# A change to a kernel

A Trainium2 kernel in Tile. Each change is traced through the code before it is run; then its result is given, and at the end why.

## The kernel

This version passes the check below.

~~~python
from contextlib import ExitStack
import concourse.bass as bass
import concourse.tile as tile
from concourse import mybir
from concourse._compat import with_exitstack
from concourse.masks import make_identity
F32 = mybir.dt.float32
F16 = mybir.dt.float16
I32 = mybir.dt.int32
U32 = mybir.dt.uint32
AF = mybir.ActivationFunctionType
ALU = mybir.AluOpType
AX = mybir.AxisListType
P = 128
S = 512
D = 128
NH = 8
C = 64
NC = S // C
NJ = S // P
NQ = S - (C - 1)
HID = 512
NE = 8
HG = 4
TCK = dict(schedule_with_timeline_sim=True)
PR = {}
from contextlib import nullcontext
BG = 0
BUFS = {
    "hf": 1, "v": 7, "vs": 1, "xg": 1, "b4": 1, "we": 2, "hh": 1, "hl": 1, "th0": 1, "th1": 1, "th2": 1, "ga": 1, "xn": 1, "xf": 1,
    "t": 3, "s": 4, "eT": 4, "dT": 3, "e": 2, "d": 2, "wf": 2, "w2": 3, "prod": 1, "gt": 1, "gx": 1, "lr": 1,
}
SAME = {
    "fs": "th0", "f1": "th1", "fy": "th2", "fx": "ga", "ehh": "xh", "ehl": "xl", "eb": "hf",
}
PSUM = {"a": 1, "e": 1, "c": 2, "q": 2, "y": 2}
TAGS = {}
OFF = {
    "p0": 0.0, "pq": 0.1, "a0": 0.3, "a1": 0.5, "a2": 0.6, "pe": 0.8, "pd": 1.5, "px": 2.3, "b0": 2.9, "b1": 3.1, "b2": 3.2, "pv": 3.9,
    "ss": 4.3, "comb": 4.8,
    "pre": -2.0, "l0": 0.4, "l0step": 2.6, "ew": 2.0, "ewstep": 2.0, "slots": 19.5, "scat": 20.0, "scatstep": 0.25,
    "tile": 31.0, "tilestep": 0.6, "fin": 54.0, "finstep": 1.0,
}
@with_exitstack
def kernel_body(ctx: ExitStack, tc: tile.TileContext, a: dict, out: bass.AP, taps=None, stages=3):
    nc = tc.nc
    x_d = a["x"]
    NB = x_d.shape[0]
    G = NB * NJ
    NT = G + NE
    const = ctx.enter_context(tc.tile_pool(name="const", bufs=1))
    dram = ctx.enter_context(tc.tile_pool(name="dram", bufs=1, space=bass.MemoryType.DRAM))
    sm = ctx.enter_context(tc.tile_pool(name="sm", bufs=2))
    wk = ctx.enter_context(tc.tile_pool(name="wk", bufs=2))
    psum = {}
    for tag, n in PSUM.items():
        psum[tag] = ctx.enter_context(tc.tile_pool(name="ps_" + tag, bufs=n, space=bass.MemoryType.PSUM))
    def ps(tag, name):
        tag = TAGS.get(tag, tag)
        return psum[tag].tile([P, 512], F32, tag=tag, name=name)
    def W(tag, shape, dt, name):
        t = SAME.get(tag, tag)
        return wk.tile(shape, dt, tag=t, name=name, bufs=BUFS.get(t, 2))
    def pr(k):
        return tc.high_priority(PR[k]) if k in PR else nullcontext()
    def tap(name, ap):
        if taps is not None:
            taps(nc, name, ap)
    def mm(o, l, r, start, stop):
        nc.tensor.matmul(o, lhsT=l, rhs=r, start=start, stop=stop)
    def mm3(o, wh, wl, rh, rl, start, stop):
        mm(o, wh, rl, start, False)
        mm(o, wh, rh, False, False)
        mm(o, wl, rh, False, stop)
    def load(name, shape, src, pool=const, eng=None):
        t = pool.tile(shape, F32, tag=name, name=name)
        (eng or nc.sync).dma_start(t[:], src)
        return t
    def split_to(hi, lo, src, scale=1.0, hi_on=None, lo_on=None):
        if hi_on in (None, nc.scalar):
            nc.scalar.activation(hi, src, AF.Copy, scale=scale)
        else:
            hi_on.tensor_scalar(hi, src, scale, None, ALU.mult)
        if lo_on is nc.gpsimd:
            nc.gpsimd.tensor_tensor(lo, src, hi, ALU.subtract)
        else:
            nc.vector.scalar_tensor_tensor(lo, src, scale, hi, ALU.mult, ALU.subtract)
    def split(src, shape, name, pool=const, scale=1.0):
        hi = pool.tile(shape, F16, tag=name + "h", name=name + "h")
        lo = pool.tile(shape, F16, tag=name + "l", name=name + "l")
        split_to(hi[:], lo[:], src, scale)
        return hi, lo
    def rsqrt(dst, src, shape, name):
        t = sm.tile(shape, F32, tag="rq", name=f"rq{name}")
        nc.vector.tensor_scalar(t[:].bitcast(I32), src.bitcast(I32), 1, None, ALU.logical_shift_right)
        nc.vector.tensor_scalar(dst.bitcast(I32), t[:].bitcast(I32), -1, 0x5F3759DF, ALU.mult, ALU.add)
        for _ in range(3):
            nc.vector.tensor_tensor(t[:], dst, dst, ALU.mult)
            nc.vector.scalar_tensor_tensor(t[:], t[:], -0.5, src, ALU.mult, ALU.mult)
            nc.vector.scalar_tensor_tensor(dst, t[:], 1.5, dst, ALU.add, ALU.mult)
    tok = lambda v: v.rearrange("(j p) d -> p j d", p=P)
    ident = const.tile([P, P], F32, tag="ident", name="ident")
    make_identity(nc, ident)
    mhalf = const.tile([P, NJ], F32, tag="mhalf", name="mhalf")
    nc.gpsimd.memset(mhalf[:], -0.5)
    ones = const.tile([P, 1], F32, tag="ones", name="ones")
    nc.gpsimd.memset(ones[:], 1.0)
    ones2 = const.tile([2, P], F16, tag="ones2", name="ones2")
    nc.gpsimd.memset(ones2[:], 1.0)
    onesq = const.tile([P, P], F32, tag="onesq", name="onesq")
    nc.gpsimd.memset(onesq[:], 1.0)
    delta = const.tile([P, NH, NJ, NC], F32, tag="delta", name="delta")
    nc.gpsimd.memset(delta[:], 0.0)
    for i in range(NC):
        nc.gpsimd.memset(delta[(i % 2) * C : (i % 2 + 1) * C, :, i // 2, i], 1.0)
    zrow = const.tile([C, D], F32, tag="zrow", name="zrow")
    nc.gpsimd.memset(zrow[:], 0.0)
    ln = const.tile([P, NB, NJ, 4], F32, tag="ln", name="ln")
    xrh = const.tile([P, NB, S], F16, tag="xrh", name="xrh")
    xrl = const.tile([P, NB, S], F16, tag="xrl", name="xrl")
    csum = const.tile([P, NB, NC], F32, tag="csum", name="csum")
    aff = const.tile([P, NE, G], F32, tag="aff", name="aff")
    posi = const.tile([P, G], I32, tag="posi", name="posi")
    alpha = const.tile([P, G], F32, tag="alpha", name="alpha")
    tei = const.tile([1, NT], I32, tag="tei", name="tei")
    wah = {k: const.tile([P, NH, D], F16, tag="h" + k, name="h" + k) for k in ("ka", "qa", "qb", "wv")}
    wal = {k: const.tile([P, NH, D], F16, tag="l" + k, name="l" + k) for k in ("ka", "qa", "qb", "wv")}
    x1_d = dram.tile([NB, S, D], F32, tag="x1_d", name="x1_d")
    x2_d = dram.tile([NB, S, 2 * D], F16, tag="x2_d", name="x2_d")
    s_d = dram.tile([NB, S, D], F32, tag="s_d", name="s_d")
    xslot = dram.tile([NT * P, 2 * D], F16, tag="xslot", name="xslot")
    yslot = dram.tile([NT * P, D], F32, tag="yslot", name="yslot")
    we_d = dram.tile([NE, P, 4 * HID], F16, tag="we_d", name="we_d")
    be_d = dram.tile([NE, 2, HID + D], F16, tag="be_d", name="be_d")
    act = nc.scalar
    xts = {}
    bg = nc.scalar if BG else nc.sync
    def load_x(b):
        xts[b] = W("xt", [P, NJ, D], F32, f"xt{b}")
        bg.dma_start(xts[b][:], tok(x_d[b]))
    load_x(0)
    wabc = W("t", [P, 3, D], F32, "wabc")
    act.dma_start(wabc[:], a["wabcT"].rearrange("k d e -> d k e"))
    babc = load("babc", [P, 3], a["babcT"], const, act)
    w1nn = W("wf", [P, 2, HID], F32, "w1nn")
    w2nn = W("w2", [P, 2, HID], F32, "w2nn")
    w1T, w1n, w2T, w2n = w1nn[:, 0], w1nn[:, 1], w2nn[:, 0], w2nn[:, 1]
    m4 = lambda v: v.rearrange("p (m d) -> p m d", m=4)
    act.dma_start(w1T, a["l0w1T"])
    act.dma_start(m4(w1n), a["l0w1"].rearrange("(m p) d -> p m d", p=P))
    b1 = load("b1", [P, 4], a["l0b1T"])
    nc.sync.dma_start(m4(w2T), a["l0w2T"].rearrange("(m p) d -> p m d", p=P))
    nc.sync.dma_start(w2n, a["l0w2"])
    b2 = load("b2", [P, 1], a["l0b2T"])
    cent = load("cent", [P, NE], a["centT"])
    wkT = W("wf", [P, NH, D], F32, "wkT")[:]
    wqT = W("w2", [P, NH, D], F32, "wqT")[:]
    few = W("xg", [P, 4, D], F32, "few")
    nc.sync.dma_start(wkT, a["wkT"])
    mw0 = few[:, 0]
    nc.sync.dma_start(mw0, a["mw0"])
    gsB = few[:, 2]
    nc.sync.dma_start(gsB, a["gs"].partition_broadcast(P).rearrange("p o d -> p (o d)"))
    gs = load("gs", [P, 1], a["gsT"])
    wv = W("b4", [P, NH, D], F32, "wv")
    nc.sync.dma_start(wv[:], a["wv"].rearrange("p (h d) -> p h d", h=NH))
    mw1 = load("mw1", [P, D], a["mw1"])
    mw1T = few[:, 1]
    nc.sync.dma_start(mw1T, a["mw1T"])
    gr = load("gr", [P, 1], a["grT"])
    grB = few[:, 3]
    nc.sync.dma_start(grB, a["gr"].partition_broadcast(P).rearrange("p o d -> p (o d)"))
    nc.sync.dma_start(wqT, a["wqT"])
    wst = load("wst", [P, NH], a["wstep"])
    wgt = load("wgt", [P, NH], a["wgate"])
    wmd = const.tile([P, 2, NH], F32, tag="wmd", name="wmd")
    nc.sync.dma_start(wmd[:, 0], a["wmom"])
    nc.sync.dma_start(wmd[:, 1], a["wdecay"])
    gam = load("gam", [P, NH], a["gammaT"])
    wc = W("w2", [P, NH, D], F32, "wc")
    nc.sync.dma_start(wc[:], a["wcomb"].rearrange("(h p) d -> p h d", p=P))
    lng = load("lng", [P, NE], a["lngT"])
    lnb = load("lnb", [P, NE], a["lnbT"])
    eb1 = W("eb", [NE, HID], F32, "eb1")
    nc.sync.dma_start(eb1[:], a["eb1"])
    eb2 = const.tile([NE, D], F32, tag="eb2", name="eb2")
    nc.sync.dma_start(eb2[:], a["eb2"])
    stile = load("stile", [1, NT, NE], a["stile"])
    wabh, wabl = split(wabc[:], [P, 3, D], "wabc")
    bhalf = const.tile([P, 3], F32, tag="bhalf", name="bhalf")
    nc.vector.tensor_scalar(bhalf[:], babc[:], 0.5, None, ALU.mult)
    s1 = const.tile([P, HID], F16, tag="s1", name="s1")
    nc.scalar.activation(s1[:], w1T, AF.Sign)
    s2 = const.tile([P, 4, D], F16, tag="s2", name="s2")
    nc.scalar.activation(s2[:], m4(w2T), AF.Sign)
    al1 = const.tile([P, 4], F32, tag="al1", name="al1")
    al2 = const.tile([P, 1], F32, tag="al2", name="al2")
    nc.scalar.activation(w1n, w1n, AF.Abs)
    nc.vector.tensor_reduce(al1[:], m4(w1n), AX.X, ALU.add)
    nc.vector.tensor_scalar(al1[:], al1[:], 1.0 / D, None, ALU.mult)
    nc.scalar.activation(w2n, w2n, AF.Abs)
    nc.vector.tensor_reduce(al2[:], w2n, AX.X, ALU.add)
    nc.vector.tensor_scalar(al2[:], al2[:], 1.0 / HID, None, ALU.mult)
    al2h = const.tile([P, 1], F32, tag="al2h", name="al2h")
    nc.vector.tensor_scalar(al2h[:], al2[:], 0.5, None, ALU.mult)
    b2h = const.tile([P, 1], F32, tag="b2h", name="b2h")
    nc.vector.tensor_scalar(b2h[:], b2[:], 0.5, None, ALU.mult)
    ceh, cel = split(cent[:], [P, NE], "cent", scale=16.0)
    def memory_weights_1():
        nc.gpsimd.tensor_tensor(wkT, wkT, gsB.unsqueeze(1).to_broadcast([P, NH, D]), ALU.mult)
        nc.vector.tensor_scalar(wst[:], wst[:], gs[:], None, ALU.mult)
        nc.vector.tensor_scalar(wgt[:], wgt[:], gr[:], None, ALU.mult)
        nc.vector.tensor_scalar(wmd[:, 0], wmd[:, 0], gs[:], None, ALU.mult)
        nc.vector.tensor_scalar(wmd[:, 1], wmd[:, 1], gs[:], -1.0, ALU.mult, ALU.mult)
        nc.vector.tensor_scalar(gs[:], gs[:], -16.0, None, ALU.mult)
        nc.vector.tensor_scalar(gam[:], gam[:], 1.0, None, ALU.add)
        split_to(wah["wv"][:], wal["wv"][:], wv[:], gs[:])
        nc.gpsimd.tensor_tensor(wqT, wqT, grB.unsqueeze(1).to_broadcast([P, NH, D]), ALU.mult)
        nc.gpsimd.tensor_tensor(wc[:], wc[:], gam[:].unsqueeze(2).to_broadcast([P, NH, D]), ALU.mult)
    def memory_weights_2(key):
        for g in range(2):
            pw = ps("q", f"pw{key}{g}")
            for h4 in range(4):
                h = g * 4 + h4
                l = wkT if key == "ka" else wqT
                r = wkT[:, h] if key == "qa" else mw0
                mm(pw[:, h4 * D : (h4 + 1) * D], l[:, h], r, True, True)
            hv = wah[key][:, g * 4 : g * 4 + 4].rearrange("p h d -> p (h d)")
            lv = wal[key][:, g * 4 : g * 4 + 4].rearrange("p h d -> p (h d)")
            split_to(hv, lv, pw[:], {"ka": 0.5, "qa": 1.0, "qb": 64.0}[key])
    memory_weights_1()
    wch, wcl = split(wc[:], [P, NH, D], "wc", scale=64.0)
    wsth, wstl = split(wst[:], [P, NH], "wst")
    wgth, wgtl = split(wgt[:], [P, NH], "wgt")
    w1eh, w1el = split(mw1[:], [P, D], "w1e", scale=16.0)
    w1dh, w1dl = split(mw1T, [P, D], "w1d", scale=8.0)
    nc.vector.tensor_scalar(mw1[:], mw1[:], 64.0, None, ALU.mult)
    w1vh, w1vl = split(mw1[:], [P, D], "w1v")
    lnm = const.tile([P, NE, NE], F32, tag="lnm", name="lnm")
    nc.gpsimd.memset(lnm[:], 0.0)
    for e in range(NE):
        nc.gpsimd.tensor_copy(lnm[:, e, e : e + 1], lnb[:, e : e + 1])
    nc.gpsimd.tensor_scalar(lng[:], lng[:], 8.0, None, ALU.mult)
    bacc_ = const.tile([NE, HID], F32, tag="bacc", name="bacc")
    nc.vector.tensor_copy(bacc_[:], eb1[:])
    def expert_weights(e):
        wf = W("b4", [P, 2, HID], F32, f"wf{e}")
        bg.dma_start(wf[:, 0], a["ew1"][e])
        bg.dma_start(wf[:, 1].rearrange("p (m d) -> p m d", m=4), a["ew2"][e].rearrange("(m p) d -> p m d", p=P))
        wo = W("we", [P, 4, HID], F16, f"wo{e}")
        split_to(wo[:, 0], wo[:, 1], wf[:, 0], lng[:, e : e + 1])
        split_to(wo[:, 2], wo[:, 3], wf[:, 1], 16.0, lo_on=None)
        bg.dma_start(we_d[e], wo[:].rearrange("p k f -> p (k f)"))
        pb = ps("y", f"pb{e}")
        mm(pb[:NE], lnm[:, e], wf[:, 0], True, True)
        nc.vector.tensor_tensor(bacc_[:], pb[:NE], bacc_[:], ALU.add)
        if e == NE - 1:
            for src, scale, r in ((bacc_, 8.0, slice(0, HID)), (eb2, 128.0, slice(HID, HID + D))):
                bf = W("hf", [NE, HID], F32, f"bf{r.start}")[:, : r.stop - r.start]
                nc.vector.tensor_scalar(bf, src[:], scale, None, ALU.mult)
                bo = W("th2", [NE, 2, HID], F16, f"bo{r.start}")[:, :, : r.stop - r.start]
                split_to(bo[:, 0], bo[:, 1], bf)
                bg.dma_start(be_d[:, :, r], bo)
    def clear_slots():
        zero = W("we", [P, 4, 2 * D], F16, "zero")
        nc.gpsimd.memset(zero[:], 0.0)
        for g in range(0, NT, 4):
            nc.sync.dma_start(xslot[g * P : (g + 4) * P, :].rearrange("(t p) d -> p t d", p=P), zero[:])
    def stats(xt, name):
        st = sm.tile([P, NJ, nc.vector.BN_STATS_DIM], F32, tag="bst", name=f"st{name}")
        mv = sm.tile([P, NJ, 2], F32, tag="bmv", name=f"mv{name}")
        for j in range(NJ):
            nc.vector.bn_stats(st[:, j], xt[:, j])
        for j in range(NJ):
            nc.vector.bn_aggr(mv[:, j], st[:, j])
        return mv
    def layer0(b):
        xt = xts[b]
        mv = stats(xt, f"a{b}")
        rs = sm.tile([P, 2, NJ], F32, tag="brs", name=f"rs{b}")
        nc.gpsimd.tensor_scalar(rs[:, 0], mv[:, :, 1], 1e-5, None, ALU.add)
        nc.gpsimd.tensor_tensor(rs[:, 0], rs[:, 0], mhalf[:], ALU.pow)
        nc.vector.scalar_tensor_tensor(rs[:, 1], mv[:, :, 0], -1.0, rs[:, 0], ALU.mult, ALU.mult)
        xn = W("xn", [P, NJ, D], F32, f"xn{b}")
        for j in range(NJ):
            nc.scalar.activation(xn[:, j], xt[:, j], AF.Identity, bias=rs[:, 1, j : j + 1], scale=rs[:, 0, j : j + 1])
        pt = ps("y", f"pt{b}")
        for j in range(NJ):
            nc.tensor.transpose(pt[:, j * P : (j + 1) * P], xn[:, j], ident[:])
        xh = W("xh", [P, S], F16, f"xh{b}")
        xl = W("xl", [P, S], F16, f"xl{b}")
        split_to(xh[:], xl[:], pt[:])
        yield
        hh = W("hh", [P, 4, S], F16, f"hh{b}")
        hl = W("hl", [P, 4, S], F16, f"hl{b}")
        for m in range(4):
            ph = ps("y", f"ph{b}_{m}")
            mm(ph[:], s1[:, m * P : (m + 1) * P], xh[:], True, False)
            mm(ph[:], s1[:, m * P : (m + 1) * P], xl[:], False, True)
            hf = W("hf", [P, S], F32, f"hf{b}_{m}")
            nc.scalar.activation(hf[:], ph[:], AF.Gelu, bias=b1[:, m : m + 1], scale=al1[:, m : m + 1])
            split_to(hh[:, m], hl[:, m], hf[:], hi_on=nc.vector, lo_on=nc.gpsimd)
            yield
        th = []
        for k in range(3):
            pp = ps("y", f"pp{b}_{k}")
            mm3(pp[:], wabh[:, k], wabl[:, k], xh[:], xl[:], True, True)
            t = W(f"th{k}", [P, S], F32, f"th{b}_{k}")
            if k == 1:
                nc.scalar.activation(t[:], pp[:], AF.Tanh, bias=babc[:, 1:2])
            else:
                nc.scalar.activation(t[:], pp[:], AF.Tanh, bias=bhalf[:, k : k + 1], scale=0.5)
            th.append(t)
            yield
        ga = W("ga", [P, S], F32, f"ga{b}")
        nc.gpsimd.tensor_scalar(ga[:], th[0][:], 0.5, 0.5, ALU.mult, ALU.add)
        nc.vector.scalar_tensor_tensor(th[1][:], th[0][:], 1.0, th[1][:], ALU.subtract, ALU.mult)
        nc.vector.tensor_tensor_scan(ga[:], ga[:], th[1][:], 0.0, ALU.mult, ALU.add)
        nc.vector.scalar_tensor_tensor(ga[:], th[2][:], 1.0, ga[:], ALU.add, ALU.mult)
        yield
        pz = ps("y", f"pz{b}")
        for m in range(4):
            mm(pz[:], s2[:, m], hh[:, m], m == 0, False)
            mm(pz[:], s2[:, m], hl[:, m], False, m == 3)
        z = W("th0", [P, S], F32, f"z{b}")
        nc.scalar.activation(z[:], pz[:], AF.Identity, bias=b2[:], scale=al2[:])
        tz = W("th1", [P, S], F32, f"tz{b}")
        nc.scalar.activation(tz[:], pz[:], AF.Tanh, bias=b2h[:], scale=al2h[:])
        nc.vector.scalar_tensor_tensor(z[:], tz[:], 1.0, z[:], ALU.add, ALU.mult)
        nc.gpsimd.tensor_tensor(z[:], z[:], ga[:], ALU.mult)
        yield
        po = ps("y", f"po{b}")
        for j in range(NJ):
            nc.tensor.transpose(po[:, j * P : (j + 1) * P], z[:, j * P : (j + 1) * P], ident[:])
        xb = xt[:].rearrange("p j d -> p (j d)")
        nc.vector.scalar_tensor_tensor(xb, po[:], -0.125, xb, ALU.mult, ALU.add)
        bg.dma_start(tok(x1_d[b]), xt[:])
        tap(f"x1_{b}", xt[:])
        yield
        mv = stats(xt, f"b{b}")
        va = sm.tile([P, 3, NJ], F32, tag="va", name=f"va{b}")
        rv = sm.tile([P, NJ], F32, tag="rv", name=f"rv{b}")
        rq = sm.tile([P, 3, NJ], F32, tag="rqo", name=f"rqo{b}")
        nc.vector.tensor_scalar(va[:, 0], mv[:, :, 1], 1e-5, None, ALU.add)
        nc.vector.reciprocal(rv[:], va[:, 0])
        nc.vector.tensor_tensor(rv[:], rv[:], mv[:, :, 1], ALU.mult)
        nc.vector.tensor_scalar(va[:, 1], rv[:], 1e-6, None, ALU.add)
        nc.vector.tensor_scalar(va[:, 2], rv[:], 1e-5, None, ALU.add)
        rsqrt(rq[:], va[:], [P, 3, NJ], f"p{b}")
        nc.vector.tensor_copy(ln[:, b, :, 1], rq[:, 0])
        nc.vector.scalar_tensor_tensor(ln[:, b, :, 0], mv[:, :, 0], -1.0, rq[:, 0], ALU.mult, ALU.mult)
        nc.vector.tensor_tensor(ln[:, b, :, 2], rq[:, 1], va[:, 1], ALU.mult)
        rr = sm.tile([P, NJ], F32, tag="rr", name=f"rr{b}")
        nc.vector.tensor_tensor(rr[:], rq[:, 0], rq[:, 1], ALU.mult)
        r3 = sm.tile([P, NJ, 2], F32, tag="r3", name=f"r3{b}")
        nc.vector.tensor_tensor(r3[:, :, 0], rq[:, 0], rq[:, 2], ALU.mult)
        nc.vector.tensor_tensor(r3[:, :, 1], ln[:, b, :, 0], rq[:, 2], ALU.mult)
        xr = W("xn", [P, NJ, D], F32, f"xr{b}")
        xf = W("xf", [P, NJ, D], F32, f"xf{b}")
        for j in range(NJ):
            nc.vector.tensor_scalar(
                xr[:, j], xt[:, j], mv[:, j, 0:1], rr[:, j : j + 1], ALU.subtract, ALU.mult
            )
            nc.scalar.activation(xf[:, j], xt[:, j], AF.Identity, bias=r3[:, j, 1:2], scale=r3[:, j, 0:1])
        xg = W("xg", [P, NJ, 2, D], F16, f"xg{b}")
        split_to(xg[:, :, 0], xg[:, :, 1], xf[:], lo_on=nc.gpsimd)
        bg.dma_start(tok(x2_d[b]), xg[:].rearrange("p j t d -> p j (t d)"))
        yield
        pt = ps("y", f"ptr{b}")
        for j in range(NJ):
            nc.tensor.transpose(pt[:, j * P : (j + 1) * P], xr[:, j], ident[:])
        split_to(xrh[:, b], xrl[:, b], pt[:])
        nc.vector.tensor_reduce(csum[:, b], pt[:].rearrange("p (c k) -> p c k", c=NC), AX.X, ALU.add)
        pa = ps("y", f"pa{b}")
        for j in range(NJ):
            r = slice(j * P, (j + 1) * P)
            mm3(pa[:, j * NE : (j + 1) * NE], xrh[:, b, r], xrl[:, b, r], ceh[:], cel[:], True, True)
        nc.vector.tensor_copy(
            aff[:, :, b * NJ : (b + 1) * NJ].rearrange("p e g -> p g e"),
            pa[:, : NJ * NE].rearrange("p (g e) -> p g e", g=NJ),
        )
    def slots():
        n = NE * G
        big = W("hh", [P, 4, n], F32, "slots0")
        gmask, incf, tot, rk = (big[:, k] for k in range(4))
        big = W("hl", [P, 3, NE, G], F32, "slots1")
        em8, oh, oh16 = (big[:, k] for k in range(3))
        oh16 = oh16.rearrange("p e g -> p (e g)").bitcast(F16)[:, :n]
        inc = incf.rearrange("p (e g) -> p e g", e=NE)
        sq2 = W("xf", [P, 4, P], F32, "slots2")
        upper = sq2[:, 0]
        up16, on16 = (sq2[:, k].bitcast(F16)[:, :P] for k in (1, 2))
        bg.dma_start(em8, a["em8"])
        bg.dma_start(upper, a["upper"])
        bg.dma_start(gmask, a["gmask"])
        nc.gpsimd.tensor_copy(up16, upper)
        nc.gpsimd.memset(on16, 1.0)
        B = lambda name, shape, dt=F32: const.tile(shape, dt, tag=name, name=name)
        amax = B("amax", [P, G])
        nc.vector.tensor_reduce(amax[:], aff[:].rearrange("p e g -> p g e"), AX.X, ALU.max)
        bc = lambda t: t[:].unsqueeze(1).to_broadcast([P, NE, G])
        nc.vector.tensor_tensor(oh, aff[:], bc(amax), ALU.is_equal)
        nc.vector.tensor_tensor(oh, oh, em8, ALU.mult)
        eid = B("eid", [P, G])
        nc.vector.tensor_reduce(eid[:], oh.rearrange("p e g -> p g e"), AX.X, ALU.min)
        nc.vector.tensor_tensor(oh, em8, bc(eid), ALU.is_equal)
        nc.vector.tensor_copy(oh16, oh.rearrange("p e g -> p (e g)"))
        prk = ps("y", "prk")
        mm(prk[:, :n], up16, oh16, True, True)
        nc.vector.tensor_copy(rk, prk[:, :n])
        ptot = ps("y", "ptot")
        mm(ptot[:, :n], on16, oh16, True, True)
        nc.vector.tensor_copy(tot, ptot[:, :n])
        nc.vector.tensor_tensor_scan(incf, gmask, tot, 0.0, ALU.mult, ALU.add)
        npd = B("npd", [P, NE], I32)
        nc.vector.tensor_scalar(npd[:], inc[:, :, G - 1], float(P - 1), None, ALU.add)
        nc.vector.tensor_scalar(npd[:], npd[:], 7, 7, ALU.logical_shift_right, ALU.logical_shift_left)
        npf = B("npf", [P, NE])
        nc.vector.tensor_copy(npf[:], npd[:])
        one8 = B("one8", [P, NE])
        nc.gpsimd.memset(one8[:], 1.0)
        ends = B("ends", [P, NE])
        nc.vector.tensor_tensor_scan(ends[:], one8[:], npf[:], 0.0, ALU.mult, ALU.add)
        nc.vector.tensor_tensor(npf[:], ends[:], npf[:], ALU.subtract)
        nc.vector.tensor_tensor(tot, incf, tot, ALU.subtract)
        nc.vector.tensor_tensor(tot, rk, tot, ALU.add)
        tv = tot.rearrange("p (e g) -> p e g", e=NE)
        nc.vector.tensor_tensor(tv, tv, npf[:].unsqueeze(2).to_broadcast([P, NE, G]), ALU.add)
        nc.vector.tensor_tensor(tv, tv, oh, ALU.mult)
        posf = B("posf", [P, G])
        nc.vector.tensor_reduce(posf[:], tv.rearrange("p e g -> p g e"), AX.X, ALU.add)
        nc.vector.tensor_copy(posi[:], posf[:])
        nc.vector.tensor_tensor(
            stile[:], stile[:], ends[0:1].unsqueeze(1).to_broadcast([1, NT, NE]), ALU.is_ge
        )
        tef = B("tef", [1, NT])
        nc.vector.tensor_reduce(tef[:], stile[:], AX.X, ALU.add)
        nc.vector.tensor_scalar(tei[:], tef[:], float(NE - 1), None, ALU.min)
        nc.vector.tensor_tensor(amax[:], amax[:], ln[:, :, :, 2].rearrange("p b j -> p (b j)"), ALU.mult)
        nc.scalar.activation(alpha[:], amax[:], AF.Tanh, scale=1.0 / 32)
        nc.vector.tensor_scalar(alpha[:], alpha[:], 0.5, 0.5, ALU.mult, ALU.add)
        tap("pos", posi[:])
        tap("tei", tei[:])
    def scatter(b):
        xg = W("xg", [P, NJ, 2 * D], F16, f"xs{b}")
        bg.dma_start(xg[:], tok(x2_d[b]))
        for j in range(NJ):
            g = b * NJ + j
            nc.gpsimd.indirect_dma_start(
                xslot[:, :],
                bass.IndirectOffsetOnAxis(ap=posi[:, g : g + 1].bitcast(U32), axis=0),
                xg[:, j],
                None,
            )
            yield
    def expert_tile(t):
        e = nc.sync.value_load(tei[0:1, t : t + 1], min_val=0, max_val=NE - 1)
        w = W("we", [P, 4, HID], F16, f"we{t}")
        nc.sync.dma_start(w[:].rearrange("p k f -> p (k f)"), we_d[bass.ds(e, 1)].rearrange("o p f -> (o p) f"))
        bb = W("be", [2, HID + D], F16, f"be{t}")
        nc.sync.dma_start(bb[:], be_d[bass.ds(e, 1)].rearrange("o k f -> (o k) f"))
        xs = W("xs", [P, 2, P], F16, f"xs{t}")
        nc.sync.dma_start_transpose(xs[:], xslot[t * P : (t + 1) * P, :])
        yield
        ph = ps("y", f"eh{t}")
        for m in range(4):
            r = slice(m * P, (m + 1) * P)
            mm3(ph[:, r], w[:, 0, r], w[:, 1, r], xs[:, 0], xs[:, 1], True, False)
            mm(ph[:, r], bb[:, r], ones2[:], False, True)
        hh = W("ehh", [P, HID], F16, f"ehh{t}")
        hl = W("ehl", [P, HID], F16, f"ehl{t}")
        nc.scalar.activation(hh[:], ph[:], AF.Relu)
        nc.vector.scalar_tensor_tensor(hl[:], ph[:], 0.0, hh[:], ALU.max, ALU.subtract)
        yield
        py = ps("y", f"ey{t}")[:, :D]
        for m in range(4):
            r = slice(m * P, (m + 1) * P)
            mm3(py, hh[:, r], hl[:, r], w[:, 2, r], w[:, 3, r], m == 0, False)
        mm(py, ones2[:], bb[:, HID:], False, True)
        ys = W("ys", [P, D], F32, f"ys{t}")
        nc.scalar.activation(ys[:], py, AF.Copy, scale=1.0 / 128)
        bg.dma_start(yslot[t * P : (t + 1) * P, :], ys[:])
    def finish(b):
        for i in range(0, NJ, 2):
            js = slice(i, i + 2)
            st = W("fs", [P, 2, D], F32, f"fs{b}_{i}")
            bg.dma_start(st[:], tok(s_d[b])[:, js])
            xo = W("f1", [P, 2, D], F32, f"f1{b}_{i}")
            bg.dma_start(xo[:], tok(x1_d[b])[:, js])
            yt = W("fy", [P, 2, D], F32, f"fy{b}_{i}")
            xn = W("fx", [P, 2, D], F32, f"fx{b}_{i}")
            for k in range(2):
                j = i + k
                g = b * NJ + j
                nc.gpsimd.indirect_dma_start(
                    yt[:, k], None, yslot[:, :], bass.IndirectOffsetOnAxis(ap=posi[:, g : g + 1].bitcast(U32), axis=0)
                )
                nc.scalar.activation(xn[:, k], xo[:, k], AF.Identity, bias=ln[:, b, j, 0:1], scale=ln[:, b, j, 1:2])
                nc.vector.scalar_tensor_tensor(yt[:, k], yt[:, k], alpha[:, g : g + 1], xn[:, k], ALU.mult, ALU.add)
            nc.scalar.activation(xn[:], yt[:], AF.Tanh, scale=0.5)
            nc.vector.scalar_tensor_tensor(yt[:], xn[:], 1.0, yt[:], ALU.add, ALU.mult)
            nc.gpsimd.tensor_tensor(yt[:], yt[:], st[:], ALU.mult)
            nc.gpsimd.tensor_tensor(yt[:], yt[:], xo[:], ALU.add)
            bg.dma_start(tok(out[b])[:, js], yt[:])
            yield
    pre = {}
    def prelude(b):
        xh, xl = xrh[:, b], xrl[:, b]
        prod = W("prod", [P, 2, NH, NC], F32, f"prod{b}")
        nc.vector.tensor_tensor(
            prod[:].rearrange("p k h c -> p (k h) c"),
            wmd[:].rearrange("p k h -> p (k h)").unsqueeze(2).to_broadcast([P, 2 * NH, NC]),
            csum[:, b].unsqueeze(1).to_broadcast([P, 2 * NH, NC]),
            ALU.mult,
        )
        pgt = ps("y", f"pgate{b}")[:, : 2 * NH * NC]
        mm(pgt, onesq[:], prod[:].rearrange("p k h c -> p (k h c)"), True, True)
        gt = W("gt", [P, 2, NH, NC], F32, f"gt{b}")
        nc.scalar.activation(gt[:].rearrange("p k h c -> p (k h c)"), pgt, AF.Tanh, scale=0.5 / C)
        nc.gpsimd.tensor_scalar(gt[:], gt[:], 0.5, 0.5, ALU.mult, ALU.add)
        nc.gpsimd.memset(gt[:, :, :, 0], 0.0)
        yield
        pl = ps("y", f"pl{b}")
        og = W("og", [P, NJ, NH], F32, f"og{b}")
        lr = W("lr", [P, NJ, NH], F32, f"lr{b}")
        nc.gpsimd.memset(og[:], 0.0)
        for k in range(NJ):
            r = slice(k * P, (k + 1) * P)
            mm3(pl[:, k * NH : (k + 1) * NH], xh[:, r], xl[:, r], wsth[:], wstl[:], True, True)
        pgo = pl[:, NJ * NH : 2 * NJ * NH]
        for k in range(NJ):
            n = min(P, NQ - k * P)
            q0 = C - 1 + k * P
            mm3(pgo[:n, k * NH : (k + 1) * NH], xh[:, q0 : q0 + n], xl[:, q0 : q0 + n], wgth[:], wgtl[:], True, True)
        nc.scalar.activation(lr[:].rearrange("p k h -> p (k h)"), pl[:, : NJ * NH], AF.Tanh, scale=0.5)
        nc.vector.tensor_scalar(lr[:], lr[:], 1.0, -0.005, ALU.add, ALU.mult)
        nc.scalar.activation(og[:, :3].rearrange("p k h -> p (k h)"), pgo[:, : 3 * NH], AF.Tanh, scale=0.5)
        nc.scalar.activation(og[: NQ - 3 * P, 3], pgo[: NQ - 3 * P, 3 * NH : 4 * NH], AF.Tanh, scale=0.5)
        nc.vector.tensor_scalar(og[:], og[:], 1.0, 0.25 / 64, ALU.add, ALU.mult)
        yield
        sh = [P, NH, NJ, NC]
        f2 = lambda t: t.rearrange("p h i c -> p (h i c)")
        gx = W("gx", [P, 2, NH * NJ * NC], F32, f"gx{b}")
        g4 = gx[:].rearrange("p k (h i c) -> p k h i c", h=NH, i=NJ)
        for k in range(2):
            nc.gpsimd.tensor_copy(g4[:, k], gt[:, k].unsqueeze(2).to_broadcast(sh))
        wt = W("wt", sh, F32, f"wt{b}")
        nc.vector.tensor_tensor_scan(gx[:, 0], gx[:, 0], delta[:].rearrange("p h i c -> p (h i c)"), 0.0, ALU.mult, ALU.add)
        nc.vector.tensor_tensor_scan(f2(wt[:]), gx[:, 1], gx[:, 0], 0.0, ALU.mult, ALU.add)
        for k in range(NJ):
            nc.gpsimd.tensor_tensor(wt[:, :, k], wt[:, :, k], lr[:, k].unsqueeze(2).to_broadcast([P, NH, NC]), ALU.mult)
        tap(f"wt{b}", wt[:])
        pre[b] = (xh, xl, wt, og)
    groups = {}
    accs = {}
    def group(b, g):
        if (b, g) not in groups:
            if g == 0:
                accs[b] = W("acc", [P, NJ, D], F32, f"acc{b}")
            v = []
            ss = sm.tile([P, NJ, HG], F32, tag="ss", name=f"ss{b}_{g}", bufs=2)
            groups[b, g] = (v, ss)
        return groups[b, g]
    KW = [NQ - P * i for i in range(NJ)]
    KO = [sum(KW[:i]) for i in range(NJ + 1)]
    def weigh(n, w, lh, ll, qh, ql):
        wf = W("wf", [P, KO[NJ]], F32, f"wf{n}")
        w2 = W("w2", [P, 2, KO[NJ]], F16, f"w2{n}")
        for k, bl in enumerate(((0,), (1,), (2, 3))):
            pc = ps("c", f"pc{n}{k}")
            for i in bl:
                o = KO[i] - KO[bl[0]]
                r = slice(i * P, (i + 1) * P)
                mm3(pc[:, o : o + KW[i]], lh[:, r], ll[:, r], qh[:, i * P :], ql[:, i * P :], True, True)
            for i in bl:
                o = KO[i] - KO[bl[0]]
                m = KW[i] - 1
                nc.vector.tensor_tensor(
                    wf[:, KO[i] : KO[i] + m].rearrange("p (c k) -> p c k", k=C),
                    pc[:, o : o + m].rearrange("p (c k) -> p c k", k=C),
                    w[:, i, 2 * i : NC - 1].unsqueeze(2).to_broadcast([P, m // C, C]),
                    ALU.mult,
                )
                nc.vector.tensor_scalar(
                    wf[:, KO[i] + m : KO[i + 1]], pc[:, o + m : o + m + 1], w[:, i, NC - 1 : NC], None, ALU.mult
                )
            r = slice(KO[bl[0]], KO[bl[-1] + 1])
            split_to(w2[:, 0, r], w2[:, 1, r], wf[:, r], lo_on=SC_LO[k])
            yield
        wts[n] = w2
    wts = {}
    SC_LO = [nc.gpsimd, nc.vector, nc.gpsimd]
    def weighted(o, t, w2):
        for i in range(NJ):
            r = slice(KO[i], KO[i + 1])
            mm3(o[:, i * P :], t[:, i], t[:, NJ + i], w2[:, 0, r], w2[:, 1, r], False, i == NJ - 1)
    def attend(b, h):
        xh, xl, wt, og = pre[b]
        n = f"{b}_{h}"
        p0 = ps("a", f"p0_{n}")
        mm3(p0[:], wah["ka"][:, h], wal["ka"][:, h], xh, xl, True, True)
        t = W("t", [P, S], F32, f"t{n}")
        nc.scalar.activation(t[:], p0[:], AF.Tanh)
        sf = W("sf", [P, S], F32, f"sf{n}")
        nc.vector.scalar_tensor_tensor(sf[:], t[:], 1.0, p0[:], ALU.add, ALU.mult)
        s = W("s", [P, 2, S], F16, f"s{n}")
        split_to(s[:, 0], s[:, 1], sf[:], lo_on=nc.gpsimd)
        nc.vector.scalar_tensor_tensor(sf[:], t[:], 1.0, sf[:], ALU.subtract, ALU.mult)
        nc.gpsimd.tensor_tensor(t[:], t[:], sf[:], ALU.subtract)
        yield
        xqh, xql = xh[:, C - 1 :], xl[:, C - 1 :]
        pq = ps("q", f"pq{n}")[:, :NQ]
        mm3(pq, wah["qa"][:, h], wal["qa"][:, h], xqh, xql, True, True)
        q2 = W("qf", [P, 2, NQ], F16, f"qf{n}")
        split_to(q2[:, 0], q2[:, 1], pq, 1.0 / 16)
        yield
        yield from weigh(f"a{n}", wt[:, h], xh, xl, q2[:, 0], q2[:, 1])
        pe = ps("e", f"pe{n}")
        mm3(pe[:], wah["wv"][:, h], wal["wv"][:, h], xh, xl, True, False)
        mm3(pe[:], w1eh[:], w1el[:], s[:, 0], s[:, 1], False, True)
        e = W("e", [P, 2, S], F16, f"e{n}")
        split_to(e[:, 0], e[:, 1], pe[:], 1.0 / 16)
        eT = W("eT", [P, 2 * NJ, D], F16, f"eT{n}")
        nc.sync.dma_start_transpose(eT[:], e[:].rearrange("p t s -> p (t s)"))
        yield
        pd = ps("a", f"pd{n}")
        mm3(pd[:], w1dh[:], w1dl[:], e[:, 0], e[:, 1], True, True)
        nc.vector.scalar_tensor_tensor(t[:], t[:], 1.0, pd[:], ALU.add, ALU.mult)
        d = W("d", [P, 2, S], F16, f"d{n}")
        split_to(d[:, 0], d[:, 1], t[:], lo_on=nc.gpsimd)
        dT = W("dT", [P, 2 * NJ, D], F16, f"dT{n}")
        nc.sync.dma_start_transpose(dT[:], d[:].rearrange("p t s -> p (t s)"))
        yield
        px = ps("q", f"px{n}")[:, :NQ]
        mm3(px, wah["qb"][:, h], wal["qb"][:, h], xqh, xql, True, False)
        weighted(px, dT, wts.pop(f"a{n}"))
        sq = W("sq", [P, NQ], F32, f"sq{n}")
        nc.scalar.activation(sq[:], px, AF.Tanh, scale=1.0 / 128)
        nc.vector.scalar_tensor_tensor(sq[:], sq[:], 1.0, px, ALU.add, ALU.mult)
        s2_ = W("s2", [P, 2, NQ], F16, f"sx{n}")
        split_to(s2_[:, 0], s2_[:, 1], sq[:], lo_on=nc.gpsimd)
        yield
        yield from weigh(f"b{n}", wt[:, h], s[:, 0], s[:, 1], s2_[:, 0], s2_[:, 1])
        v, ss = group(b, h // HG)
        hg = h % HG
        pv = ps("q", f"pv{n}")[:, :NQ]
        mm3(pv, w1vh[:], w1vl[:], s2_[:, 0], s2_[:, 1], True, False)
        weighted(pv, eT, wts.pop(f"b{n}"))
        v2 = W("v", [P, 2, S], F16, f"v{n}")
        nc.gpsimd.memset(v2[:, :, NQ:], 0.0)
        split_to(v2[:, 0, :NQ], v2[:, 1, :NQ], pv, 2.0**-13)
        v.append(v2)
        vT = W("vT", [P, 2, NJ, D], F16, f"vT{n}")
        nc.sync.dma_start_transpose(vT[:].rearrange("p t j d -> p (t j) d"), v2[:].rearrange("p t s -> p (t s)"))
        yield
        vs = W("vs", [P, NJ, D], F32, f"vs{n}")
        nc.gpsimd.tensor_tensor(vs[:], vT[:, 0], vT[:, 1], ALU.add)
        for k in range(NJ):
            nc.scalar.activation(vs[:, k], vs[:, k], AF.Square, accum_out=ss[:, k, hg : hg + 1])
    def combine(b, g):
        og = pre[b][3]
        v, ss = groups[b, g]
        acc = accs[b]
        hs = slice(g * HG, (g + 1) * HG)
        sc = sm.tile([P, NJ, HG], F32, tag="sc", name=f"sc{b}_{g}", bufs=2)
        rq = sm.tile([P, NJ, HG], F32, tag="scq", name=f"scq{b}_{g}", bufs=2)
        nc.vector.tensor_scalar(ss[:], ss[:], 1.0 / D, 1e-6, ALU.mult, ALU.add)
        rsqrt(rq[:], ss[:], [P, NJ, HG], f"c{b}_{g}")
        nc.vector.tensor_tensor(sc[:], og[:, :, hs], rq[:], ALU.mult)
        yield
        for hg in range(HG):
            h = g * HG + hg
            py = ps("y", f"py{b}_{h}").rearrange("p (k d) -> p k d", k=NJ)
            for k in range(NJ):
                m = min(P, NQ - k * P)
                r = slice(k * P, k * P + m)
                mm3(py[:m, k], v[hg][:, 0, r], v[hg][:, 1, r], wch[:, h], wcl[:, h], True, True)
                if h == 0:
                    nc.vector.tensor_scalar(acc[:m, k], py[:m, k], sc[:m, k, hg : hg + 1], None, ALU.mult)
                else:
                    nc.vector.scalar_tensor_tensor(
                        acc[:m, k], py[:m, k], sc[:m, k, hg : hg + 1], acc[:m, k], ALU.mult, ALU.add
                    )
            yield
        if g == NH // HG - 1:
            sv = s_d[b]
            nc.sync.dma_start(sv[: C - 1, :], zrow[: C - 1, :])
            nc.sync.dma_start(sv[C - 1 : C - 1 + 3 * P, :].rearrange("(k p) d -> p k d", p=P), acc[:, :3])
            nc.sync.dma_start(sv[C - 1 + 3 * P :, :], acc[: NQ - 3 * P, 3])
            tap(f"s_{b}", acc[:, :3])
            tap(f"s3_{b}", acc[:65, 3])
    work = []
    def add(t0, dt, f, *args):
        work.append((t0, len(work), dt, f, args))
    def run():
        import heapq
        heapq.heapify(work)
        n = len(work)
        live = {}
        while work:
            t, k, dt, f, args = heapq.heappop(work)
            if f is not None:
                i = 0
                gen = f(*args)
                if gen is None:
                    continue
                t0 = t
            else:
                gen, t0, i = args
            try:
                next(gen)
            except StopIteration:
                continue
            i += 1
            nt = t0 + (dt[i] if isinstance(dt, (list, tuple)) else i * dt)
            heapq.heappush(work, (nt, k, dt, None, (gen, t0, i)))
    o = OFF
    add(-3.0, 0.01, layer0, 0)
    for i, key in enumerate(("ka", "qa", "qb")):
        add(-2.9 + 0.05 * i, 0, memory_weights_2, key)
    stg = [o[k] for k in ("p0", "pq", "a0", "a1", "a2", "pe", "pd", "px", "b0", "b1", "b2", "pv", "ss")]
    for b in range(NB):
        add(NH * b + o["pre"], 0.05, prelude, b)
        for h in range(NH):
            add(NH * b + h, stg, attend, b, h)
        for g in range(NH // HG):
            add(NH * b + g * HG + HG - 1 + o["comb"], [0, 0.2, 0.4, 0.6, 0.8, 1.0], combine, b, g)
        if b:
            add(min(o["l0"] + o["l0step"] * (b - 1), NH * b - 4), o["l0step"] / 13, layer0, b)
            add(min(o["l0"] + o["l0step"] * (b - 1), NH * b - 4) - 1.5, 0, load_x, b)
    last = min(o["slots"], NH * NB)
    shift = last - o["slots"]
    add(-0.5, 0, clear_slots)
    for e in range(NE):
        add(o["ew"] + o["ewstep"] * min(e, (last - o["ew"]) / o["ewstep"] * e / NE), 0, expert_weights, e)
    add(last, 0, slots)
    for b in range(NB):
        add(o["scat"] + shift + NJ * b * o["scatstep"], o["scatstep"], scatter, b)
    for t in range(NT):
        add(o["tile"] + shift + t * o["tilestep"], [0, 0.8, 1.1], expert_tile, t)
    for b in range(NB):
        add(max(o["fin"] + shift + b * o["finstep"], o["tile"] + shift + NT * o["tilestep"] + 1.2, NH * (b + 1) + 5.6), o["finstep"] / 2, finish, b)
    run()
def constants(nb):
    import numpy as np
    f = np.float32
    G = nb * NJ
    em8 = np.broadcast_to((np.arange(NE, dtype=f) - NE)[None, :, None], (P, NE, G))
    upper = np.triu(np.ones((P, P), f), 1)
    gmask = np.ones((P, NE, G), f)
    gmask[:, :, 0] = 0
    stile = np.broadcast_to((np.arange(G + NE, dtype=f) * P)[None, :, None], (1, G + NE, NE))
    return {
        "em8": np.ascontiguousarray(em8),
        "upper": upper,
        "gmask": gmask.reshape(P, NE * G),
        "stile": np.ascontiguousarray(stile),
    }
def host_arrays(i):
    import numpy as np
    f = lambda v: np.ascontiguousarray(v)
    g = {k: np.asarray(v) for k, v in i.items()}
    wkv = g["L1_attn_w_kv"]
    wk, wv = wkv[:, : NH * D], wkv[:, NH * D :]
    per_head_T = lambda w: f(w.reshape(D, NH, D).transpose(2, 1, 0))
    return {
        "x": f(g["L0_attn_inputs"]),
        "wabcT": f(np.stack([g["L0_attn_Wa"].T, g["L0_attn_Wb"].T, g["L0_attn_Wc"].T])),
        "babcT": f(np.stack([g["L0_attn_ba"], g["L0_attn_bb"], g["L0_attn_bc"]], 1)),
        "l0w1": f(g["L0_ffn_w1"]),
        "l0w1T": f(g["L0_ffn_w1"].T),
        "l0b1T": f(g["L0_ffn_b1"].reshape(4, P).T),
        "l0w2": f(g["L0_ffn_w2"]),
        "l0w2T": f(g["L0_ffn_w2"].T),
        "l0b2T": f(g["L0_ffn_b2"].reshape(D, 1)),
        "gs": f(g["L1_attn_store_norm_g"].reshape(1, D)),
        "gr": f(g["L1_attn_retrieve_norm_g"].reshape(1, D)),
        "gsT": f(g["L1_attn_store_norm_g"].reshape(D, 1)),
        "grT": f(g["L1_attn_retrieve_norm_g"].reshape(D, 1)),
        "wkT": per_head_T(wk),
        "wqT": per_head_T(g["L1_attn_w_q"]),
        "wv": f(wv),
        "wstep": f(g["L1_attn_w_step"]),
        "wmom": f(g["L1_attn_w_mom"]),
        "wdecay": f(g["L1_attn_w_decay"]),
        "wgate": f(g["L1_attn_w_gate"]),
        "wcomb": f(g["L1_attn_w_combine"]),
        "gammaT": f(g["L1_attn_mh_gamma"].reshape(NH, D).T),
        "mw0": f(g["L1_attn_mem_w0"]),
        "mw1": f(g["L1_attn_mem_w1"]),
        "mw1T": f(g["L1_attn_mem_w1"].T),
        "centT": f(g["L1_ffn_centroids"].T),
        "lngT": f(g["L1_ffn_ln_g"].T),
        "lnbT": f(g["L1_ffn_ln_b"].T),
        "ew1": f(g["L1_ffn_w1"]),
        "eb1": f(g["L1_ffn_b1"]),
        "ew2": f(g["L1_ffn_w2"]),
        "eb2": f(g["L1_ffn_b2"]),
        **constants(g["L0_attn_inputs"].shape[0]),
    }
def kernel(**inputs):
    import concourse.bacc as bacc
    from concourse.bass_utils import run_bass_kernel_spmd
    arrays = host_arrays(inputs)
    nc = bacc.Bacc("TRN2", target_bir_lowering=False, num_devices=1)
    a = {
        k: nc.dram_tensor(f"in_{k}_dram", v.shape, mybir.dt.from_np(v.dtype), kind="ExternalInput").ap()
        for k, v in arrays.items()
    }
    out = nc.dram_tensor("out_0_dram", arrays["x"].shape, F32, kind="ExternalOutput").ap()
    with tile.TileContext(nc, **TCK) as tc:
        kernel_body(tc, a, out)
    r = run_bass_kernel_spmd(nc, [{f"in_{k}_dram": v for k, v in arrays.items()}], core_ids=[0])
    return r.results[0]["out_0_dram"]
~~~

## The check

Each version is built for the chip and then run in the instruction-level simulator with its race detector on. The run must end, and the outputs must be finite and agree with the reference within bounds. A version can fail by a data race, a semaphore race, a deadlock, NaN or inf, wrong values, a read of memory that it has not written, or a refusal by the build. The simulator fills memory that was never written with NaN and refuses most reads of bytes that still belong to an earlier tile. Tile gives a tile its slot at its first write; tiles of one tag take their slots in the order in which the code first writes them, while other ready work may be reordered; a deadlock over slots is found when the kernel is built.

## Change 1, to the kernel above

~~~diff
--- before.py
+++ after.py
@@ -35,6 +35,7 @@
 }
 PSUM = {"a": 1, "e": 1, "c": 2, "q": 2, "y": 2}
 TAGS = {}
+L0D = [0, 0.4, 0.6, 0.8, 1.0, 1.2, 1.4, 1.6, 1.8, 2.0, 2.5, 2.9, 3.9]
 OFF = {
     "p0": 0.0, "pq": 0.1, "a0": 0.3, "a1": 0.5, "a2": 0.6, "pe": 0.8, "pd": 1.5, "px": 2.3, "b0": 2.9, "b1": 3.1, "b2": 3.2, "pv": 3.9,
     "ss": 4.3, "comb": 4.8,
@@ -379,22 +380,23 @@
             aff[:, :, b * NJ : (b + 1) * NJ].rearrange("p e g -> p g e"),
             pa[:, : NJ * NE].rearrange("p (g e) -> p g e", g=NJ),
         )
+    kept = {}
+    def slot_constants():
+        for k, shape in (("em8", [P, NE, G]), ("upper", [P, P]), ("gmask", [P, NE * G])):
+            kept[k] = load(k, shape, a[k])[:]
+        for k in ("up16", "on16"):
+            kept[k] = const.tile([P, P], F16, tag=k, name=k)[:]
+        nc.gpsimd.tensor_copy(kept["up16"], kept["upper"])
+        nc.gpsimd.memset(kept["on16"], 1.0)
     def slots():
         n = NE * G
-        big = W("hh", [P, 4, n], F32, "slots0")
-        gmask, incf, tot, rk = (big[:, k] for k in range(4))
-        big = W("hl", [P, 3, NE, G], F32, "slots1")
-        em8, oh, oh16 = (big[:, k] for k in range(3))
-        oh16 = oh16.rearrange("p e g -> p (e g)").bitcast(F16)[:, :n]
+        big = W("hh", [P, 2, n], F32, "slots0")
+        incf, tot = (big[:, k] for k in range(2))
+        big = W("hl", [P, 2, n], F32, "slots1")
+        rk, oh = big[:, 0], big[:, 1].rearrange("p (e g) -> p e g", e=NE)
+        oh16 = W("s2", [P, n], F16, "slots2")[:]
         inc = incf.rearrange("p (e g) -> p e g", e=NE)
-        sq2 = W("xf", [P, 4, P], F32, "slots2")
-        upper = sq2[:, 0]
-        up16, on16 = (sq2[:, k].bitcast(F16)[:, :P] for k in (1, 2))
-        bg.dma_start(em8, a["em8"])
-        bg.dma_start(upper, a["upper"])
-        bg.dma_start(gmask, a["gmask"])
-        nc.gpsimd.tensor_copy(up16, upper)
-        nc.gpsimd.memset(on16, 1.0)
+        em8, gmask, up16, on16 = (kept[k] for k in ("em8", "gmask", "up16", "on16"))
         B = lambda name, shape, dt=F32: const.tile(shape, dt, tag=name, name=name)
         amax = B("amax", [P, G])
         nc.vector.tensor_reduce(amax[:], aff[:].rearrange("p e g -> p g e"), AX.X, ALU.max)
@@ -716,6 +718,7 @@
             heapq.heappush(work, (nt, k, dt, None, (gen, t0, i)))
     o = OFF
     add(-3.0, 0.01, layer0, 0)
+    add(-0.4, 0, slot_constants)
     for i, key in enumerate(("ka", "qa", "qb")):
         add(-2.9 + 0.05 * i, 0, memory_weights_2, key)
     stg = [o[k] for k in ("p0", "pq", "a0", "a1", "a2", "pe", "pd", "px", "b0", "b1", "b2", "pv", "ss")]
@@ -726,8 +729,9 @@
         for g in range(NH // HG):
             add(NH * b + g * HG + HG - 1 + o["comb"], [0, 0.2, 0.4, 0.6, 0.8, 1.0], combine, b, g)
         if b:
-            add(min(o["l0"] + o["l0step"] * (b - 1), NH * b - 4), o["l0step"] / 13, layer0, b)
-            add(min(o["l0"] + o["l0step"] * (b - 1), NH * b - 4) - 1.5, 0, load_x, b)
+            t0 = o["l0"] + o["l0step"] * (b - 1)
+            add(t0, L0D, layer0, b)
+            add(t0 - 1.5, 0, load_x, b)
     last = min(o["slots"], NH * NB)
     shift = last - o["slots"]
     add(-0.5, 0, clear_slots)
~~~

### Trace

1. The diff, hunk by hunk.
 - A new list `L0D` holds 13 offsets, 0 to 3.9.
 - `slot_constants()` is added. It creates const tiles `em8`, `upper`, `gmask`, `up16`, `on16`, loads three by DMA, and fills two on GpSimd.
 - `slots()` now uses tag `hh` for `incf, tot`, tag `hl` for `rk, oh`, and tag `s2` for `oh16`. It no longer uses `xf`, and its three DMAs are gone.
 - `add(-0.4, 0, slot_constants)` is added.
 - For `b >= 1`, `layer0` runs at `t0` with delays `L0D` instead of `l0step/13`. The `min(..., NH*b-4)` is dropped, and `load_x` moves with `t0`.

2. Does `L0D` have enough entries? `layer0` yields once after the first split, four times in the `m` loop, three in the `k` loop, then after `ga`, after `z`, after the `x1_d` store and after the `x2_d` store. That makes 12 yields and 13 segments. `run()` indexes `dt[i]` with i from 1 to 12, and `dt[12]` = 3.9 exists, so no index error occurs.

3. Does dropping the `min` move anything? For b=1 the terms were 0.4 against 4, for b=2 3.0 against 12, and for b=7 16.0 against 52. The first term was always the smaller, so the starts are unchanged.

4. The segments of layer 0 are now:
 - 0: `xn`, `xh`, `xl`
 - 0.4 to 1.0: the four `hh`/`hl` parts
 - 1.2 to 1.6: `th`
 - 1.8: `ga`
 - 2.0: `z`
 - 2.5: the `xt` update
 - 2.9: `ln`, `xr`, `xf`, `xg`
 - 3.9: `xrh`, `xrl`, `csum`, `aff`

 The next batch starts at 2.6, so two batches overlap in code order.

5. Can the overlap break the one-buffer tag `xn`? `xn{b+1}` is written at 2.6 and its transposes are in the same segment. `xr{b}` is written at 2.9 and read at 3.9. The next `xn` tile comes at 5.2, from batch b+2. No tile of the tag comes between 2.9 and 3.9, so it holds.

6. Tag `hh`: `hh{b}` is last read at 2.0 by `mm(pz[:], s2[:, m], hh[:, m], ...)`, and `hh{b+1}` is first written at 3.0. Tag `xh` is last read at 1.6, before 2.6. Tag `xt` has two buffers: `xt{b}` is last used at 2.9, and `load_x(b+2)` falls at 5.2 - 1.5 = 3.7. Each y-bank tile is consumed within its own segment.

7. `slot_constants` at -0.4: each DMA writes its full shape, `upper` is read by a GpSimd copy in SBUF, and `on16` is a memset. All precede `slots`, and Tile supplies the waits. The const pool never releases them. At G=32 the growth is 1024+512+1024+256+256 = 3072 bytes per partition; the total cannot be formed cheaply here. Operands are legal: GpSimd touches only SBUF, and the matmuls take F16.

8. New layouts in `slots()`. With G=32, n=256. `slots0` is 2·256·4 = 2048 bytes in `hh`, whose slot is 4·512·2 = 4096 bytes. `rk` is now flat `[P, n]`, and so is `tot`. `oh` is viewed as `[P, NE, G]`. `oh16` is 512 bytes in `s2`, whose other tiles are 2·449·2 = 1796 bytes. Shapes agree.

9. Can `slots2` in `s2`, which has two buffers, deadlock? At 19.5 the tiles `sx` of attend heads 16 (px at 18.3, pv at 19.9) and 17 (px at 19.3) are both live. The write of `oh16` must wait for head 16's pv reads, which come later in code. Those reads need `q` and `c` PSUM, `w2` and `eT`, none of which needs `oh16` or a `y` bank. Other ready work may go ahead, so no cycle is visible.

10. How many batches are there? `NB = x_d.shape[0]` is not printed as a number. The schedule indicates 8. In the passing code the last `layer0` would start at 0.4+2.6·6 = 16.0 and its last segment fall at 18.4, just under `slots` at 19.5. Scatters then run 20 to 28, before `tile` at 31. The 40 expert tiles run to about 55, beside attention that ends near 68. The old `[P, 4, n]` F32 tile in `hh` was also exactly 4096 bytes at n=256. With NB=4 attention would end near 36 and these offsets would lose their purpose.

11. When is the last routing score written now, at NB=8? `layer0(7)` starts at 16.0. Its segment at 2.9 lands on 18.9 and writes `ln[:, 7, :, 2]`, in time. Its final segment lands on 16.0 + 3.9 = 19.9 and holds the copy into `aff[:, :, b * NJ : (b + 1) * NJ]`, columns 28 to 31.

12. When is it read? `last = min(19.5, 64)` = 19.5, and `add(last, 0, slots)` is popped at 19.5. `slots` is one body without yields, so `nc.vector.tensor_reduce(amax[:], aff[:].rearrange("p e g -> p g e"), AX.X, ALU.max)` is traced whole before the 19.9 segment. Batch 6 starts at 13.4 and finishes at 17.3, so columns 0 to 27 are written. Columns 28 to 31 have no writer earlier in program order.

13. Could Tile repair the order? Its dependencies come from accesses in traced order. The later `aff` write is seen as a write after a read and is made to follow the reduce. No memset or other line fills `aff`, which is a fresh const tile. The reduce therefore reads never-written bytes, NaN in the simulator. Any continued run would carry it into `amax` and `alpha` for batch 7, and the equality test would find no expert.

14. Remaining readers: `prelude(7)` at 54 reads `csum` and `xrh`, long after 19.9. `prelude(1)` at 6 follows batch 1's end at 4.3. `scatter(7)` at 27 follows the `x2_d` store at 18.9. These are in order.

15. Weighing: slot reuse, shapes and constants hold. The `aff` read at 19.5 ahead of its write at 19.9 is fixed by code order and would be met on every schedule if the batch count is 8. The forecast is a read of never-written memory in `slots`, with NaN as its consequence; a batch count below 8 would leave that fault out.

Verdict before the run: it reads memory that it has not written, or goes out of bounds (chance of passing: 10 in 100).

### Result

The version read memory that it had not written, or went out of bounds.

~~~text
RuntimeError: Attempt to read data for sbuf tensor aff_110 (id: 17) accessed memory that's partially uninitialized
~~~

## Trying a fix

Steps 11 to 13 found this fault: the partly uninitialized `aff_110` is tile `aff`, read at 19.5, before the 19.9 segment. A repair must trace `slots` after 19.9 and before the first `scatter` at 20.0; moving only `"slots"` keeps every `L0D` delay.

~~~diff
--- before.py
+++ after.py
@@ -40,5 +40,5 @@
     "p0": 0.0, "pq": 0.1, "a0": 0.3, "a1": 0.5, "a2": 0.6, "pe": 0.8, "pd": 1.5, "px": 2.3, "b0": 2.9, "b1": 3.1, "b2": 3.2, "pv": 3.9,
     "ss": 4.3, "comb": 4.8,
-    "pre": -2.0, "l0": 0.4, "l0step": 2.6, "ew": 2.0, "ewstep": 2.0, "slots": 19.5, "scat": 20.0, "scatstep": 0.25,
+    "pre": -2.0, "l0": 0.4, "l0step": 2.6, "ew": 2.0, "ewstep": 2.0, "slots": 19.95, "scat": 20.0, "scatstep": 0.25,
     "tile": 31.0, "tilestep": 0.6, "fin": 54.0, "finstep": 1.0,
 }
~~~

At eight batches, `slots` at 19.95 follows the final `aff` copy at 19.9 and precedes `scatter(0)` at 20.0. `shift` stays 0 and the expert-weight times stay put. Head 16's `pv` reads now precede `oh16` in code, so its `s2` slot waits only on earlier work. No space is added. The remaining risk is a changed schedule or a numerical fault hidden by the first message; both look small. Chance of passing: 90 in 100.

The patched version passed the check.

The pass confirms the new order: `slots` at 19.95 follows the `aff` copy at 19.9; no chip ran it. The patch cures the fault and keeps all of `L0D`; `slots` merely stands 0.45 later in the trace. "A repair must trace `slots` after 19.9" is too strong: a last `L0D` entry of 3.4 would put the copy at 19.4, though no run tested that. The margins are 0.05 on each side.

## Why change 1 failed

Dependencies follow traced order, so a write traced after a read is placed behind it and cannot feed it. The failed read, and the pass once `slots` was traced later, agree with that rule.

In the kernel before the change the step was `o["l0step"] / 13` = 0.2. The last segment of `layer0(7)` fell at 16.0 + 12·0.2 = 18.4, before `slots`.

A chip would be harmed too: it would route batch 7 by whatever bytes SBUF held in those columns.

The trace in hindsight. Steps 11 to 13 decided it. Step 10 rested on a guess of 8 batches, since `NB` is not printed. The two results settle it: at 7 or fewer the last write comes before `slots` and the first run would not have failed this way. At 9 it would fall at 18.6 + 3.9 = 22.5, and later still at more, after the 19.95 of the patched version. Step 9 left a slot deadlock open; the message is a failed read in execution, so the build very likely got through. The NaN spread of step 13 was not run, because the checker stopped at the read.

To carry over. When a change stretches the delays of a generator in a hand-timed trace schedule, compute the time of each segment whose writes another function reads, and see that it comes before that function. For a function that reads all batches at once, the last batch decides.
